# A change to a kernel

A Trainium2 kernel in raw Bass. Each change is traced through the code before it is run; then its result is given, and at the end why.

## The inputs

From the reference program:

~~~python
kernel_name = 'mk_adaln_d1_jaxref_r8_20db4c'
~~~

The reference program's inputs, by name, type and shape:

~~~text
L0_attn_x: float32 [4, 1024, 128]
L0_attn_in_ln_w: float32 [128]
L0_attn_in_ln_b: float32 [128]
L0_attn_q_ln_w: float32 [128]
L0_attn_q_ln_b: float32 [128]
L0_attn_k_ln_w: float32 [128]
L0_attn_k_ln_b: float32 [128]
L0_attn_out_ln_w: float32 [128]
L0_attn_out_ln_b: float32 [128]
L0_attn_W_in: float32 [128, 512]
L0_attn_W_out: float32 [256, 128]
L0_attn_Wq: float32 [128, 256]
L0_attn_bq: float32 [256]
L0_attn_Wk: float32 [128, 256]
L0_attn_bk: float32 [256]
L0_attn_smear_factor: float32 [16]
L0_attn_log_scale: float32 [16]
L0_ffn_Wg: float32 [8, 128]
L0_ffn_W1: float32 [8, 512, 128]
L0_ffn_b1: float32 [8, 512]
L0_ffn_W2: float32 [8, 128, 512]
L0_ffn_b2: float32 [8, 128]
L0_c: float32 [4, 128]
L0_wmod: float32 [128, 768]
~~~

## The kernel

This version passes the check below. Parts that the changes do not touch are left out, as marked.

~~~python
import math
from contextlib import ExitStack
import numpy as np
import concourse.bass as bass
from concourse import mybir
F32 = mybir.dt.float32
BF16 = mybir.dt.bfloat16
I32 = mybir.dt.int32
U32 = mybir.dt.uint32
ALU = mybir.AluOpType
ACT = mybir.ActivationFunctionType
AX = mybir.AxisListType
B, L, D = 4, 1024, 128
P = 128
NC = L // P
NT = B * NC
DE = 256
H = 16
DH = DE // H
HD = H // 2
E, HID = 8, 512
VW = DH + 1
HV = 8 * VW
EPS = 1e-5
BEHIND = 2
AHEAD = 2
REGION = B * L + P
XROWS = E * REGION + P
XW = D + 2
FT = (2 * B * L + E * (P - 1)) // P
RING = 8
AFF = 8
KNOWN = 6
FT1 = -(-(2 * B * P * KNOWN - E * (P - 1)) // P)
FT2 = FT - FT1
SEG = 2 * E
C_ID = 0
C_PM = C_ID + P
C_WQ = C_PM + 2
C_BM = C_WQ + P
C_LAM = C_BM + 2 * HV
C_WK = C_LAM + 2
C_TRI = C_WK + HD
C_ONE = C_TRI + P
C_IOTA = C_ONE + P
C_REG = C_IOTA + E
C_TAU = C_REG + E
C_ROW = C_TAU + FT
C_PAD = C_ROW + 2 * B
C_MASK = C_PAD + 1
C_N = C_MASK + H * P
SM_C = 0
SM_COL = SM_C + B
SM_HV = SM_COL + 6
SM_WG = SM_HV + 2 * H
SM_B1 = SM_WG + E
SM_N = SM_B1 + 4 * E
def slot(h):
    return 4 * (h % 8 // 2) + 2 * (h // 8) + h % 2
# ... lines 60 to 74 left out
        own = (t // DH)[:, None] == np.arange(8)[None, :].repeat(VW, 1)
# ... lines 76 to 88 left out
def until(eng, sem, value):
    if isinstance(value, int) and value <= 0:
        return
    eng.wait_ge(sem, value)
def build(nc, x, small, weights, rows, W_out, W1T, W2T, b2, wmod, consts, out):
    ctx = ExitStack()
    with ctx:
        def sb(name, shape, dt=F32):
            return ctx.enter_context(nc.sbuf_tensor(name, shape, dt))
        def psum(name, banks=1):
            return ctx.enter_context(nc.psum_tensor(name, [P, banks * 512], F32))
        def sem(name):
            return ctx.enter_context(nc.semaphore(name))
# ... lines 102 to 104 left out
        cst = sb("cst", [P, C_N])
        ident = cst[:, C_ID:C_ID + P]
# ... lines 107 to 119 left out
        deps = sb("deps", [P, H])
# ... lines 121 to 127 left out
        st = sb("st", [P, B, 6])
        mv = sb("mv", [P, AHEAD, B, 2])
        seen = sb("seen", [P, 3])
        seen_a = sb("seen_a", [P, 3])
        euler = sb("euler", [P, B])
        ve = sb("ve", [P, AHEAD, B])
        rstd = sb("rstd", [P, AHEAD, B])
        work = sb("work", [P, 4, B, D])
        ya, yb, sq, zt = (work[:, i, :, :] for i in range(4))
        qk = sb("qk", [P, 2 * DE])
        mx = sb("mx", [P, 2 * H])
        ex = sb("ex", [P, 2 * DE])
        sm = sb("sm", [P, 2, 2 * H])
        rs = sb("rs", [P, H])
        rk = sb("rk", [P, 2, H])
        k1 = sb("k1", [P, DE])
        k2 = sb("k2", [P, DE])
        kf = sb("kf", [P, 2, DE])
        kp = sb("kp", [P, B, DE])
        kw = sb("kw", [P, P])
        vs = sb("vs", [P, 2, H, VW])
        ps_ = sb("ps_", [P, B, DE])
        ep = sb("ep", [P, B, DE])
        qeo = sb("qeo", [P, 2, 2, 2, P])
        qT = sb("qT", [P, 2, 2 * P])
        qw = sb("qw", [P, 2, P])
        kT = sb("kT", [P, 2, P])
        Pm = sb("Pm", [P, H, P])
        state = sb("state", [P, B, H, 32])
        own_kv = sb("own_kv", [P, H, VW])
        oT = sb("oT", [P, 4, P])
        den = sb("den", [P, 2, H])
        epsq = sb("epsq", [P, 2, H])
        av = sb("av", [P, DE])
        gg = sb("gg", [P, DE])
        gT = sb("gT", [P, 2, P])
        nst = sb("nst", [P, 4, 6])
        nmv = sb("nmv", [P, 4, 2])
        nve = sb("nve", [P, 4])
        nmean = sb("nmean", [P, 4])
        nrs = sb("nrs", [P, 4])
        nshift = sb("nshift", [P, 4])
        nt = sb("nt", [P, 4, D])
        np_ = sb("np", [P, 3, D])
        aff = y_all[:, 4:4 + 3 * AFF, :].rearrange("p (u k) d -> p u k d", k=3)
# ... lines 173 to 216 left out
        def plan(width):
            nonlocal plan_at
            plan_at += width
            return wmod_sb[0:1, plan_at - width:plan_at]
# ... lines 221 to 224 left out
        cum2 = plan(4 * SEG).rearrange("p (i e) -> p i e", e=SEG)
        pad_i = cB[0:1, 3, 0:E + 1].bitcast(I32)
        xt = state[:, :, :, :].rearrange("p b h w -> p (b h w)")[:, 0:RING * XW].rearrange("p (u w) -> p u w", u=RING)
        ys = kp[:, :, :].rearrange("p b (u d) -> p (b u) d", d=D)
        X = nc.dram_tensor("expert_in", (XROWS, XW), F32).ap()
        Y = nc.dram_tensor("expert_out", (2 * NT * P, D), F32).ap()
        SS = psum("SS", 2)
        S0, S1 = SS[:, 0:512], SS[:, 512:]
        PA, PV, TD, TA, O, M = (psum(n) for n in ("PA", "PV", "TD", "TA", "O", "M"))
        S = (S0, S1)
        names = ("w w_k w_c w_mod w_modr w_mask w_out w_wo x_in0 x_in1 x_in2 sigE sigR ce cr cb mp mc mcb mg fold bp bc1 half_ok g1 "
                 "a_st a_mv a_ve a_rs a_y a_m a_st2 a_mv2 a_ve2 a_rs2 a_z a_zT a_za "
                 "pqk pvp mx vv vp d e ep1 sp sum r rk eq k2 ka kb k1 kf kw tq tk qT qt qw kt sc pm o u s1 st "
                 "oc g dn av gg tg gt y yc "
                 "b_out n_st n_mv n_ve n_rs n_yt n_xt n_x n_at n_zt n_pr n_af n_zT n_za "
                 "ww wb init c_r c_hT c_hs c_lg c_l c_m8 c_i8 c_if c_pk "
                 "c_us c_gap c_e2 c_w c_ps c_pl c_cnt c_di c_id c_sc0 c_sc1 c_sc2 "
                 "tile meta padd "
                 "f_xp f_xT f_ws f_m1 f_h f_m2 f_yb f_y o_v o_x "
                 + " ".join(f"f_xt{u} f_sc{u}" for u in range(RING)) + " " + " ".join(f"o_ld{c}" for c in range(NC)))
        s = {n: sem("s_" + n) for n in names.split()}
        block = ctx.enter_context(nc.Block())
        def bcast(ap, n):
            return ap.unsqueeze(2).to_broadcast([ap.shape[0], ap.shape[1], n])
        def expert_of(eng, t):
            at = meta_i[0:1, 1, t:t + 1] if isinstance(t, int) else meta_i[0:1, 1, bass.ds(t, 1)]
            return eng.value_load(at, min_val=0, max_val=E - 1)
        def tiles(n):
            every = ((0, n - 3, 0, "x"), (1, n - 2, 0, "y"), (2, n + 8, 4 * AHEAD, "a"), (3, n + 7, 4 * AHEAD, "z"))
            return [(i, m, m - lo, k) for i, m, lo, k in every if lo <= m < NT]
        def norms(n):
            return sum(len(tiles(i)) for i in range(n + 1))
        def affine_range(n):
            these = [i for i, _, _, _ in tiles(n) if i < 3]
            return (these[0], these[-1] + 1) if these else None
        def norm_input(i, m):
            if i == 3:
                return aff[:, (m - 3) % AFF, 2, :]
            return y_all[:, m % 4, :] if i == 1 else x_all[:, m, :]
        def h_tile(m):
            return aff[:, m % AFF, 0, :]
        def h_chunk(g):
            return aff[:, 4 * g % AFF:4 * g % AFF + 4, 0, :]
        def routed(c):
            return not isinstance(c, int) or c >= BEHIND
        def z_there(n):
            return not isinstance(n, int) or 4 * AHEAD <= n + 6 < NT
        def carried(n):
            return min(n, NT - B)
        heads = lambda ap: ap.rearrange("p (h f) -> p h f", f=DH)
        def outputs(c):
            if c < NC // 2:
                return y_all[:, 8 * c:8 * c + 8, :]
            at = 8 * (c - NC // 2) * D
            return w1T[:, at:at + 2 * B * D].rearrange("p (r d) -> p r d", d=D)
        def output(c, choice):
            return outputs(c).rearrange("p (b k) d -> p b k d", k=2)[:, :, choice, :]
        @block.sync
        def _(sp):
            def load_x(c):
                sp.dma_start(x_all[:, 4 * c:4 * c + 4, :],
                             x[:, c * P:(c + 1) * P, :].rearrange("b p d -> p b d")).then_inc(s[f"x_in{min(c, AHEAD)}"], 16)
            load_x(0)
            sp.dma_start(wraw[:, :], weights).then_inc(s["w"], 16)
            sp.dma_start(cst[:, 0:C_MASK], consts[:, 0:C_MASK]).then_inc(s["w_k"], 16)
            load_x(1)
            sp.dma_start(bqk[:, :], rows[:, 0:2 * DE]).then_inc(s["w_k"], 16)
            sp.dma_start(cst[:, C_MASK:], consts[:, C_MASK:]).then_inc(s["w_mask"], 16)
            sp.dma_start(wo_sb[:, :, :], W_out.rearrange("(h k) d -> k h d", h=2)).then_inc(s["w_wo"], 16)
            sp.dma_start(rowst[:, :], rows[:, 2 * DE:]).then_inc(s["w_out"], 16)
            for c in range(2, NC):
                load_x(c)
            def shift(c, b):
                n = c * 4 + b
                done = n + 1
                until(sp, s["k2"], done)
                sp.dma_start(kp[1:113, b, :], k2[0:112, :]).then_inc(s["ka"], 16)
                sp.dma_start(kp[113:128, b, :], k2[112:127, :]).then_inc(s["ka"], 16)
                if c < NC - 1:
                    until(sp, s["kf"], done)
                    sp.dma_start(kp[0:1, b, :], k2[127:128, :]).then_inc(s["kb"], 16)
            for b in range(B):
                shift(0, b)
# ... lines 308 to 313 left out
            def fetch(t):
                r = sp.value_load(meta_i[0:1, 0, t:t + 1], min_val=0, max_val=XROWS - P)
                u, turn = t % RING, t // RING
                until(sp, s[f"f_sc{u}"], 16 * turn)
                sp.dma_start(xt[:, u, :], X[bass.ds(r, P), :]).then_inc(s[f"f_xt{u}"], 16)
            sp.wait_ge(s["meta"], 1)
            sp.wait_ge(s["o"], NT)
            sp.wait_ge(s["st"], 2 * (NT - B))
            for i in range(2):
                sp.wait_ge(s[f"c_sc{i}"], 128 * KNOWN // 2)
# ... lines 324 to 337 left out
        def _(act):
# ... lines 339 to 345 left out
            act.activation(hexp[:, :], hv[:, 0, :], ACT.Exp, scale=-1.0).then_inc(s["sigE"], 1)
            act.activation(deps[:, :], hv[:, 1, :], ACT.Exp, scale=2.0).then_inc(s["sigE"], 1)
            act.wait_ge(s["mp"], 1)
            act.copy(mod[:, 0:2, 0:2 * D], S0[:, :].rearrange("p (b d) -> p b d", b=2)).then_inc(s["mc"], 1)
            act.wait_ge(s["w_k"], 32)
            def take_rest(b):
                act.wait_ge(s["mp"], b + 3)
                act.copy(mod[:, b, 2 * D:], (O, M, S0, S1)[b][:, :]).then_inc(s["mcb"], 1)
            def first_z(c):
                act.wait_ge(s["a_zT"], c + 1)
                act.activation(zT_all[:, c * 512:(c + 1) * 512], TA[:, :], ACT.Identity, bias=1.0).then_inc(s["a_za"], 1)
            def exponential(n):
                until(act, s["d"], n + 1)
                until(act, s["tq"], n)
                until(act, s["k1"], n)
                until(act, s["sum"], n)
                act.activation(ex[:, :], qk[:, :], ACT.Exp).then_inc(s["e"], 1)
            def values(n, b):
                until(act, s["pvp"], n + 1)
                until(act, s["u"], carried(n - 1))
                until(act, s["o"], n - 1)
                act.copy(vs[:, b % 2, :, 0:DH], heads(PV[:, 0:DE])).then_inc(s["vv"], 1)
                until(act, s["sp"], n - 3)
                act.copy(ps_[:, b, :], PV[:, DE:]).then_inc(s["vp"], 1)
                act.activation(ep[:, b, :], PV[:, DE:], ACT.Tanh, scale=0.5).then_inc(s["vp"], 1)
                until(act, s["vp"], 2 * n + 2)
                act.activation(ep[:, b, :], ep[:, b, :], ACT.Identity, bias=1.0).then_inc(s["ep1"], 1)
            def keys(n):
                until(act, s["tk"], n + 1)
                until(act, s["sc"], 4 * n)
                act.copy(kT[:, :, :], TD[:, 2 * P:].rearrange("p (i t) -> p i t", i=2)).then_inc(s["kt"], 1)
            def outputs_T(n):
                until(act, s["o"], n + 1)
                until(act, s["g"], n)
                act.copy(oT[:, :, :], O[:, :]).then_inc(s["oc"], 1)
            def queries(n, b):
                until(act, s["tq"], n + 1)
                until(act, s["qw"], n - 1)
                until(act, s["o"], n - 1)
                act.copy(qT[:, b % 2, :], TD[:, 0:2 * P]).then_inc(s["qT"], 1)
                until(act, s["qT"], n + 1)
                for par in range(2):
                    act.activation(qeo[:, b % 2, :, par, :], qT[:, b % 2, :].rearrange("p (i t) -> p i t", i=2), ACT.Copy,
                                   scale=cst[:, C_PM + par:C_PM + par + 1]).then_inc(s["qt"], 1)
            def normalise(n):
                until(act, s["n_rs"], 2 * n + 2)
                until(act, s["n_pr"], n)
                for i, m, count, k in tiles(n):
                    if k == "z":
                        until(act, s["n_zT"], count)
                    act.activation(nt[:, i, :], norm_input(i, m), ACT.Identity, bias=nshift[:, i:i + 1],
                                   scale=nrs[:, i:i + 1]).then_inc(s[f"n_{k}t"], 1)
            def take_h(g):
                until(act, s["c_hT"], g + 1)
                act.copy(hTs, PV[:, :]).then_inc(s["c_hs"], 1)
            def rows_of(g):
                until(act, s[f"c_sc{g % 2}"], 128 * (g // 2))
                until(act, s["n_af"], 4 * g + 7)
                act.copy(rows_at[g % 2][:, :, :, 0:D],
                         h_chunk(g).unsqueeze(2).to_broadcast([P, B, 2, D])).then_inc(s["c_r"], 1)
            def weigh(g):
                until(act, s["c_gap"], g + 1)
                act.activation(e2[:, :], gap[:, :], ACT.Exp).then_inc(s["c_e2"], 1)
# ... lines 409 to 455 left out
            def pad_region(e):
                r = act.value_load(pad_i[0:1, e:e + 1], min_val=0, max_val=XROWS - P)
                act.dma_start(X[bass.ds(r, P), :], pad[:, :]).then_inc(s["padd"], 16)
# ... lines 459 to 467 left out
            def expert(t):
                u = t % RING
                e = expert_of(act, t)
                until(act, s["f_m1"], t + 1)
                until(act, s["f_m2"], t - 1)
                for k in range(4):
                    act.activation(hT[:, u % 2, k, :], S[u % 2][:, k * P:(k + 1) * P], ACT.Gelu,
                                   bias=smallt[:, bass.ds(e * 4 + k + SM_B1, 1)]).then_inc(s["f_h"], 1)
# ... lines 476 to 498 left out
        def _(pool):
# ... lines 500 to 507 left out
            def keys(n):
                until(pool, s["rk"], n + 1)
                until(pool, s["kb"], min(n, NT - B) * 16)
                if n > NT - B:
                    until(pool, s["kf"], n)
                pool.tensor_tensor(heads(k2[:, :]), heads(ex[:, DE:]), bcast(rk[:, 1, :], DH),
                                   ALU.mult).then_inc(s["k2"], 1)
                until(pool, s["kf"], n)
                pool.tensor_tensor(heads(k1[:, :]), heads(ex[:, DE:]), bcast(rk[:, 0, :], DH),
                                   ALU.mult).then_inc(s["k1"], 1)
            def silu(n, b):
                until(pool, s["ep1"], n + 1)
                pool.tensor_tensor(ps_[:, b, :], ps_[:, b, :], ep[:, b, :], ALU.mult).then_inc(s["sp"], 1)
            def norm_power(n):
                lo, hi = tiles(n)[0][0], tiles(n)[-1][0] + 1
                until(pool, s["n_ve"], 2 * n + 2)
                pool.tensor_tensor(nrs[:, lo:hi], nve[:, lo:hi], half[:, lo:hi], ALU.pow).then_inc(s["n_rs"], 1)
                until(pool, s["n_rs"], 2 * n + 1)
                pool.tensor_tensor(nshift[:, lo:hi], nmean[:, lo:hi], nrs[:, lo:hi], ALU.mult).then_inc(s["n_rs"], 1)
            on = lambda k, lo=0: not isinstance(k, int) or lo <= k < NT
            def affine_products(n, b):
                if (span := affine_range(n)) is None:
                    return
                lo, hi = span
                for i, m, count, k in tiles(n):
                    if k != "z":
                        until(pool, s[f"n_{k}t"], count + 1)
                pool.tensor_tensor(np_[:, lo:hi, :], nt[:, lo:hi, :], grow[:, b, lo:hi, :], ALU.mult).then_inc(s["n_pr"], 1)
# ... lines 536 to 550 left out
            def send(g, i):
                at, choice, b = g % 2, i // B, i % B
                if i == 0:
                    until(pool, s["c_di"], g + 1)
                landed = s["c_sc2"] if g >= KNOWN else s[f"c_sc{at}"]
                pool.indirect_dma_start(
                    X, bass.IndirectOffsetOnAxis(ap=desti[:, at, choice, b:b + 1], axis=0),
                    rows_at[at][:, b, choice, :], None).then_inc(landed, 16)
            SENDS = {0: (0, 1, 2), 1: (3, 4, 5), 2: (6, 7)}
            def sends(c, b):
                if c > 0 and routed(c - 1):
                    for i in SENDS.get(b, ()):
                        send(c - 1 - BEHIND, i)
                if c == NC - 1 and b == 3:
                    for i in range(6):
                        send(KNOWN - 1, i)
            def gate(n, b):
                until(pool, s["av"], n + 1)
                until(pool, s["sp"], n + 1)
                until(pool, s["tg"], n)
                pool.tensor_tensor(gg[:, :], av[:, :], ps_[:, b, :], ALU.mult).then_inc(s["gg"], 1)
            def step(c, b):
# ... lines 573 to 576 left out
                if c < NC - 1:
                    until(pool, s["kf"], n + 1)
                    until(pool, s["u"], n)
                    pool.tensor_tensor(heads(kw[:, :]), heads(kf[:, b % 2, 0:P]), bcast(cst[:, C_WK:C_WK + HD], DH),
                                       ALU.mult).then_inc(s["kw"], 1)
                if n > 0:
                    gate(n - 1, (b - 1) % B)
# ... lines 584 to 603 left out
            def weigh(g):
                until(pool, s["c_gap"], g + 1)
                pool.tensor_tensor(e2[:, :], euler[:, :], gap[:, :], ALU.pow).then_inc(s["c_e2"], 1)
            def scatter(t):
                u = t % RING
                until(pool, s["f_y"], t + 1)
                pool.indirect_dma_start(
                    Y, bass.IndirectOffsetOnAxis(ap=xt[:, u, D + 1:D + 2].bitcast(I32), axis=0),
                    ys[:, u, :], None, bounds_check=2 * NT * P - 1, oob_is_err=False).then_inc(s[f"f_sc{u}"], 16)
            for i in range(6):
                send(NC - 2, i)
# ... lines 615 to 627 left out
        def _(dve):
            dve.memset(vs[:, :, :, :], 1.0).then_inc(s["g1"], 1)
            dve.memset(state[:, :, :, :], 0.0).then_inc(s["g1"], 1)
            def layernorm_sums(c, source, st_done, mv_done, ve_done):
                for b in range(B):
                    dve.bn_stats(st[:, b, :], source(b)).then_inc(s[st_done], 1)
                dve.wait_ge(s[st_done], c * 4 + 4)
                for b in range(B):
                    dve.bn_aggr(mv[:, c, b, :], st[:, b, :]).then_inc(s[mv_done], 1)
                dve.wait_ge(s[mv_done], c * 4 + 4)
                dve.tensor_scalar_add(ve[:, c, :], mv[:, c, :, 1], EPS).then_inc(s[ve_done], 1)
            def first_norm(c, dst):
                dve.wait_ge(s["a_rs"], c + 1)
                for b in range(B):
                    dve.tensor_scalar(dst[:, b, :], x_all[:, c * 4 + b, :], mv[:, c, b, 0:1], rstd[:, c, b:b + 1],
                                      ALU.subtract, ALU.mult).then_inc(s["a_y"], 1)
            def modulate_chunk(c, src):
                dve.wait_ge(s["a_y"], c * 4 + 4)
                dve.tensor_tensor(yb[:, :, :], src[:, :, :], mod[:, :, D:2 * D], ALU.mult).then_inc(s["a_m"], 1)
                dve.wait_ge(s["a_m"], 2 * c + 1)
                dve.tensor_tensor(src[:, :, :], yb[:, :, :], mod[:, :, 0:D], ALU.add).then_inc(s["a_m"], 1)
                dve.wait_ge(s["a_m"], 2 * c + 2)
                layernorm_sums(c, lambda b: src[:, b, :], "a_st2", "a_mv2", "a_ve2")
            def second_norm(c, src):
                dve.wait_ge(s["a_rs2"], c + 1)
                until(dve, s["a_zT"], c)
                for b in range(B):
                    dve.tensor_scalar(zt[:, b, :], src[:, b, :], mv[:, c, b, 0:1], rstd[:, c, b:b + 1],
                                      ALU.subtract, ALU.mult).then_inc(s["a_z"], 1)
# ... lines 657 to 660 left out
            dve.wait_ge(s["cr"], 1)
            dve.reciprocal(cE[:, :], cR[:, :]).then_inc(s["cr"], 1)
            dve.wait_ge(s["cr"], 2)
            dve.wait_ge(s["w_c"], 16)
            dve.tensor_tensor(cS[:, :], cE[:, :], cT, ALU.mult).then_inc(s["cr"], 1)
            dve.wait_ge(s["cr"], 3)
            dve.tensor_copy(cB[:, :, :], bcast(cS[:, :], P)).then_inc(s["cb"], 1)
            first_norm(0, ya)
            dve.wait_ge(s["w"], 16)
# ... lines 670 to 679 left out
            dve.wait_ge(s["sigE"], 2)
            dve.tensor_scalar_add(sig[:, 0, :], hexp[:, :], 1.0).then_inc(s["sigR"], 1)
            dve.wait_ge(s["sigR"], 1)
            dve.reciprocal(sig[:, 1, :], sig[:, 0, :]).then_inc(s["sigR"], 1)
            dve.wait_ge(s["sigR"], 2)
            dve.tensor_scalar(sig[:, 0, :], sig[:, 1, :], -1.0, 1.0, ALU.mult, ALU.add).then_inc(s["sigR"], 1)
            dve.tensor_scalar_mul(deps[:, :], deps[:, :], EPS).then_inc(s["sigR"], 1)
            second_norm(0, ya)
            dve.wait_ge(s["bp"], 1)
# ... lines 689 to 693 left out
                dve.scalar_tensor_tensor(w, src[:, :], 1.0 / D, w, ALU.mult, ALU.add).then_inc(s["bc1"], 1)
            dve.wait_ge(s["x_in1"], 16)
            layernorm_sums(1, lambda b: x_all[:, 4 + b, :], "a_st", "a_mv", "a_ve")
            first_norm(1, sq)
            def front1(n, b):
                until(dve, s["pqk"], n + 1)
                dve.tensor_reduce(mx[:, :], heads(PA[:, :]), AX.X, ALU.max).then_inc(s["mx"], 1)
                until(dve, s["mx"], n + 1)
                until(dve, s["e"], n)
                dve.tensor_tensor(heads(qk[:, :]), heads(PA[:, :]), bcast(mx[:, :], DH), ALU.subtract).then_inc(s["d"], 1)
            def front2(n, b):
                until(dve, s["e"], n + 1)
                dve.tensor_reduce(sm[:, b % 2, :], heads(ex[:, :]), AX.X, ALU.add).then_inc(s["sum"], 1)
                until(dve, s["sum"], n + 1)
                dve.reciprocal(rs[:, :], sm[:, b % 2, H:]).then_inc(s["r"], 1)
                until(dve, s["r"], n + 1)
                until(dve, s["k1"], n)
                dve.tensor_tensor(rk[:, :, :], sig[:, :, :], rs[:, :].unsqueeze(1).to_broadcast([P, 2, H]),
                                  ALU.mult).then_inc(s["rk"], 1)
            def query_sums(n, b):
                until(dve, s["sum"], n + 1)
                until(dve, s["dn"], 2 * (n - 1))
                dve.tensor_tensor(epsq[:, b % 2, :], deps[:, :], sm[:, b % 2, 0:H], ALU.mult).then_inc(s["eq"], 1)
            def front3(n, b):
                until(dve, s["k1"], n + 1)
                until(dve, s["ka"], n * 32 + 32)
                until(dve, s["kb"], n * 16 - 48)
                if isinstance(n, int) and n == 0:
                    dve.wait_ge(s["half_ok"], 3)
                until(dve, s["u"], carried(n - 1))
                until(dve, s["tk"], n - 1)
                dve.tensor_tensor(kf[:, b % 2, :], k1[:, :], kp[:, b, :], ALU.add).then_inc(s["kf"], 1)
            def back(n, b):
                until(dve, s["g"], n + 1)
                until(dve, s["eq"], n + 1)
                G = M[:, :].rearrange("p (h w) -> p h w", w=32)
                dve.tensor_tensor(den[:, 0, :], G[:, :, DH], epsq[:, b % 2, :], ALU.add).then_inc(s["dn"], 1)
                until(dve, s["dn"], 2 * n + 1)
                dve.reciprocal(den[:, 1, :], den[:, 0, :]).then_inc(s["dn"], 1)
                until(dve, s["dn"], 2 * n + 2)
                until(dve, s["gg"], n)
                dve.tensor_tensor(heads(av[:, :]), G[:, :, 0:DH], bcast(den[:, 1, :], DH), ALU.mult).then_inc(s["av"], 1)
            def queries(n, b):
                until(dve, s["qT"], n + 1)
                until(dve, s["o"], n - 1)
                dve.tensor_tensor(qw[:, b % 2, :], qT[:, b % 2, 0:P], cst[:, C_WQ:C_WQ + P], ALU.mult).then_inc(s["qw"], 1)
            def masked(n, pair):
                until(dve, s["sc"], n * 4 + 2 * pair + 2)
                until(dve, s["o"], n)
                lo = 8 * pair
                mask = cst[:, C_MASK + lo * P:C_MASK + (lo + 8) * P].rearrange("p (h i) -> p h i", i=P)
                dve.tensor_tensor(Pm[:, lo:lo + 8, :], SS[:, :].rearrange("p (h i) -> p h i", i=P), mask,
                                  ALU.mult).then_inc(s["pm"], 1)
            def carry(n, b):
                until(dve, s["s1"], n + 1)
                until(dve, s["o"], n + 1)
                for half_ in range(2):
                    own = state[:, b, 8 * half_:8 * half_ + 8, 0:VW]
                    dve.scalar_tensor_tensor(own, own, cst[:, C_LAM + half_:C_LAM + half_ + 1],
                                             own_kv[:, 8 * half_:8 * half_ + 8, :], ALU.mult, ALU.add).then_inc(s["st"], 1)
            def products(n):
                until(dve, s["u"], n + 1)
                until(dve, s["st"], 2 * n)
                dve.tensor_tensor(own_kv[:, :, :], M[:, 0:2 * HV].rearrange("p (h w) -> p h w", w=VW),
                                  cst[:, C_BM:C_BM + 2 * HV].rearrange("p (h w) -> p h w", w=VW),
                                  ALU.mult).then_inc(s["s1"], 1)
            def affine(n, b):
                lo, hi = affine_range(n)
# ... lines 762 to 770 left out
                until(dve, s["n_x"], min(n - 2, NT - 1))
                dve.tensor_tensor(aff[:, at, lo:hi, :], np_[:, lo:hi, :], move[:, b, lo:hi, :], ALU.add).then_inc(s["n_af"], 1)
                if n - 2 < NT:
                    until(dve, s["n_af"], n + 1)
                    xm = x_all[:, n - 2, :]
                    dve.tensor_tensor(xm, xm, aff[:, at, 1, :], ALU.add).then_inc(s["n_x"], 1)
            def step(c, b):
                n = c * 4 + b
                nxt = (b + 1) % B
                masked(n, 0)
                if n > 0:
                    back(n - 1, (b - 1) % B)
                if n + 1 < NT:
                    query_sums(n + 1, nxt)
                if b == 1 and c == NC - 1:
                    rank(c - BEHIND)
                masked(n, 1)
                if n + 2 < NT:
                    front1(n + 2, (b + 2) % B)
                if n + 1 < NT:
                    queries(n + 1, nxt)
                    front3(n + 1, nxt)
                if 0 < n <= NT - B:
                    carry(n - 1, (b - 1) % B)
                if c < NC - 1:
                    products(n)
# ... lines 797 to 853 left out
            def take_logits(g):
                until(dve, s["c_lg"], g + 1)
                dve.tensor_copy(lg[:, :, :].rearrange("p b e -> p (b e)"), PV[:, 0:B * E]).then_inc(s["c_l"], 1)
            def rank(g):
                until(dve, s["c_l"], g + 1)
                for b in range(B):
                    dve.max(m8[:, b, :], lg[:, b, :]).then_inc(s["c_m8"], 1)
                until(dve, s["c_m8"], g * 4 + 4)
                dve.tensor_tensor(gap[:, :], m8[:, :, 1], m8[:, :, 0], ALU.subtract).then_inc(s["c_gap"], 1)
# ... lines 863 to 875 left out
            def take_places(g):
                until(dve, s["c_ps"], g + 1)
                dve.tensor_tensor(posb[:, :, :], PV[:, 0:B * E].rearrange("p (b e) -> p b e", e=E),
                                  count[:, :].unsqueeze(1).to_broadcast([P, B, E]), ALU.add).then_inc(s["c_pl"], 1)
                until(dve, s["c_pl"], 5 * g + 1)
                dve.tensor_tensor(count[:, :], count[:, :], PV[:, B * E:(B + 1) * E], ALU.add).then_inc(s["c_cnt"], 1)
            def settle(g):
# ... lines 883 to 885 left out
                dve.tensor_tensor(posr[:, :, :], posb[:, :, :],
                                  cst[:, C_REG:C_REG + E].unsqueeze(1).to_broadcast([P, B, E]), ALU.add).then_inc(s["c_pl"], 1)
                until(dve, s[f"c_sc{g % 2}"], 128 * (g // 2))
                until(dve, s["c_w"], 3 * g + 1)
                dve.reciprocal(rows[:, :, 0, D], e3[:, :]).then_inc(s["c_w"], 1)
                dve.tensor_copy(rows[:, :, :, D + 1].bitcast(I32), ids[:, :, :]).then_inc(s["c_id"], 1)
                until(dve, s["c_pl"], 5 * g + 2)
# ... lines 893 to 897 left out
                until(dve, s["c_id"], g + 1)
                dve.tensor_scalar_add(ids[:, :, :], ids[:, :, :], float(2 * B))
                until(dve, s["c_pl"], 5 * g + 4)
                dve.tensor_reduce(dest[:, :, :], prod[:, :, :, :], AX.X, ALU.add).then_inc(s["c_pl"], 1)
                until(dve, s["c_pl"], 5 * g + 5)
                until(dve, s["c_w"], 3 * g + 3)
                until(dve, s["c_r"], g + 1)
                dve.tensor_copy(desti[:, g % 2, :, :], dest[:, :, :]).then_inc(s["c_di"], 1)
            dve.wait_ge(s["g1"], 2)
            front1(0, 0)
            modulate_chunk(1, sq)
            front2(0, 0)
            query_sums(0, 0)
            for i, dst in enumerate((grow, move)):
                dve.tensor_copy(dst[:, :, 2, :], mod[:, :, (1 - i) * D:(2 - i) * D]).then_inc(s["init"], 1)
            second_norm(1, sq)
            dve.memset(count[:, :], 0.0).then_inc(s["init"], 1)
            dve.tensor_copy(ids[:, :, :].rearrange("p b c -> p (b c)"), cst[:, C_ROW:C_ROW + 2 * B]).then_inc(s["init"], 1)
            dve.tensor_copy(tri[:, :], cst[:, C_TRI:C_TRI + P]).then_inc(s["init"], 1)
            dve.tensor_copy(one[:, :], cst[:, C_ONE:C_ONE + P]).then_inc(s["init"], 1)
            queries(0, 0)
            front1(1, 1)
            front3(0, 0)
            front2(1, 1)
            dve.wait_ge(s["x_in2"], 16 * (NC - AHEAD))
            dve.wait_ge(s["w_mask"], 16)
            dve.wait_ge(s["init"], 6)
            for c in range(NC):
                for b in range(B):
                    step(c, b)
                    if c == 0 and b == 0:
# ... lines 929 to 931 left out
                        dve.memset(pad[:, 0:D + 1], 0.0).then_inc(s["init"], 1)
                        dve.tensor_copy(pad[:, D + 1:].bitcast(I32), cst[:, C_PAD:C_PAD + 1]).then_inc(s["init"], 1)
                        dve.memset(pad_i[:, :], E * REGION).then_inc(s["init"], 1)
                        dve.memset(base[:, SEG:], float(E * REGION)).then_inc(s["init"], 1)
                        dve.wait_ge(s["mg"], 18)
            tau = cst[0:1, C_TAU:C_TAU + FT]
            def first_list():
# ... lines 939 to 956 left out
                dve.tensor_tensor(gn1[:, :, :], ge1[:, :, :], jump1[:, :].unsqueeze(1).to_broadcast([1, FT1, E]),
                                  ALU.mult).then_inc(s["tile"], 1)
                dve.tensor_reduce(meta[:, 0, 0:FT1], ge1[:, :, :], AX.X, ALU.add).then_inc(s["tile"], 1)
                dve.wait_ge(s["tile"], 14)
                dve.tensor_reduce(meta[:, 1, 0:FT1], gn1[:, :, :], AX.X, ALU.add).then_inc(s["tile"], 1)
                dve.tensor_scalar_min(meta_i[:, 1, 0:FT1], meta[:, 0, 0:FT1], float(E - 1)).then_inc(s["tile"], 1)
                dve.wait_ge(s["tile"], 16)
# ... lines 964 to 967 left out
            def second_list(part):
                done_at = lambda k: dve.wait_ge(s["tile"], 17 + k)
                if part == 0:
                    dve.wait_ge(s["c_cnt"], NC)
                    dve.tensor_tensor(pad_f[:, :], count[0:1, :], cst[0:1, C_REG:C_REG + E], ALU.add).then_inc(s["tile"], 1)
                    dve.tensor_scalar_add(upto[:, 0:E], known[:, :], float(P - 1)).then_inc(s["tile"], 1)
                    dve.tensor_scalar_add(upto[:, E:], count[0:1, :], float(P - 1)).then_inc(s["tile"], 1)
# ... lines 975 to 1009 left out
                if part == 4:
                    dve.tensor_tensor(gn2[:, :, :], ge2[:, :, :], jump2[:, :].unsqueeze(1).to_broadcast([1, FT2, SEG]),
                                      ALU.mult).then_inc(s["tile"], 1)
                    dve.tensor_reduce(meta[:, 0, FT1:], ge2[:, :, :], AX.X, ALU.add).then_inc(s["tile"], 1)
                    done_at(27)
                if part == 5:
                    dve.tensor_reduce(meta[:, 1, FT1:], gn2[:, :, :], AX.X, ALU.add).then_inc(s["tile"], 1)
                    dve.tensor_scalar(meta[:, 2, FT1:], meta[:, 0, FT1:], float(E), -float(E), ALU.is_ge,
                                      ALU.mult).then_inc(s["tile"], 1)
# ... lines 1019 to 1030 left out
            def stage_weights(t):
                u = t % RING
                until(dve, s["f_m1"], t - 3)
                dve.tensor_copy(w1s[:, u % 4, :], w1T[:, bass.ds(experts[t] * HID, HID)]).then_inc(s["f_ws"], 1)
            def stage_rows(t):
                u = t % RING
                until(dve, s["f_xp"], t + 1)
                dve.tensor_copy(xT[:, u % 4, :], (TA, TD)[u % 2][:, 0:P]).then_inc(s["f_xT"], 1)
            def gated(t):
                u, turn = t % RING, t // RING
                until(dve, s["f_m2"], t + 1)
                until(dve, s[f"f_sc{u}"], 16 * turn)
                dve.tensor_tensor(ys[:, u, :], (O, M)[u % 2][:, 0:D], b2_bc[:, bass.ds(experts[t] * D, D)],
                                  ALU.add).then_inc(s["f_yb"], 1)
                if t + 4 == FT1:
                    dve.wait_ge(s["meta"], 3)
                if t + 4 < FT:
                    experts[t + 4] = expert_of(dve, t + 4)
                until(dve, s["f_yb"], t + 1)
                dve.tensor_scalar_mul(ys[:, u, :], ys[:, u, :], xt[:, u, D:D + 1]).then_inc(s["f_y"], 1)
# ... lines 1051 to 1059 left out
            dve.wait_ge(s["ww"], 32)
            dve.wait_ge(s["pvp"], NT)
            for t in range(4):
                experts[t] = expert_of(dve, t)
# ... lines 1064 to 1108 left out
        def _(pe):
# ... lines 1110 to 1123 left out
            def first_transposes(c):
                pe.wait_ge(s["a_z"], c * 4 + 4)
                until(pe, s["a_za"], c)
                for b in range(B):
                    ins = pe.transpose(TA[:, b * P:(b + 1) * P], zt[:, b, :], ident)
                ins.then_inc(s["a_zT"], 1)
            pe.wait_ge(s["w_k"], 32)
            first_transposes(0)
            def h_transposes(g):
                until(pe, s["n_af"], 4 * g + 7)
                for b in range(B):
                    ins = pe.transpose(PV[:, b * P:(b + 1) * P], h_tile(4 * g + b), ident)
                ins.then_inc(s["c_hT"], 1)
            def logits(g):
                until(pe, s["c_hs"], g + 1)
                for b in range(B):
                    ins = pe.matmul(PV[:, b * E:(b + 1) * E], hTs[:, b * P:(b + 1) * P], wgT[:, :], start=True, stop=True)
                ins.then_inc(s["c_lg"], 1)
            def places(g):
                until(pe, s["c_us"], g + 1)
                for b in range(B + 1):
                    for a in range(min(b + 1, B)):
                        ins = pe.matmul(PV[:, b * E:(b + 1) * E], (tri if a == b else one)[:, :],
                                        used[:, a * E:(a + 1) * E], start=a == 0, stop=a == min(b, B - 1))
                ins.then_inc(s["c_ps"], 1)
            def front_qk(n, b):
                until(pe, s["d"], n)
                pe.matmul(PA[:, :], zT_all[:, n * P:(n + 1) * P], wcat[:, 0:512], start=True, stop=True).then_inc(s["pqk"], 1)
            def front_vp(n, b):
                until(pe, s["vp"], 2 * n)
                pe.matmul(PV[:, :], zT_all[:, n * P:(n + 1) * P], wcat[:, 512:], start=True, stop=True).then_inc(s["pvp"], 1)
            def queries(n):
                until(pe, s["e"], n + 1)
                until(pe, s["qT"], n)
                for i in range(2):
                    ins = pe.transpose(TD[:, i * P:(i + 1) * P], ex[:, i * P:(i + 1) * P], ident)
                ins.then_inc(s["tq"], 1)
            def scores(n, b, j):
                until(pe, s["pm"], n * 2 + j // 2)
                if isinstance(n, int) and n == 0 and j == 0:
                    pe.wait_ge(s["mcb"], B)
                r = 32 * j
                for half_ in range(2):
                    ins = pe.matmul(S[j % 2][:, half_ * 256:(half_ + 1) * 256], kT[r:r + 32, half_, :],
                                    qeo[r:r + 32, b % 2, half_, :, :], start=True, stop=True)
                ins.then_inc(s["sc"], 1)
            def values(n, b, j):
                until(pe, s["pm"], n * 2 + j % 2 + 1)
# ... lines 1172 to 1179 left out
                rhs = qT[:, b % 2, P:] if half_ else qw[:, b % 2, :]
                pe.matmul(oj, lhsT, rhs, start=True, stop=False, skip_group_check=True)
                for i in range(4):
                    h = 4 * j + i
                    ins = pe.matmul(oj[32 * i:32 * i + VW, :], vs[:, b % 2, h, :], Pm[:, slot(h), :],
                                    start=False, stop=True, tile_position=(0, 32 * i), skip_group_check=True)
                if j == 3:
                    ins.then_inc(s["o"], 1)
            def g_back(n):
                until(pe, s["oc"], n + 1)
                until(pe, s["s1"], carried(n + 1))
                until(pe, s["av"], n)
                for j in range(4):
                    ins = pe.transpose(M[:, j * P:(j + 1) * P], oT[:, j, :], ident)
                ins.then_inc(s["g"], 1)
            def t_gate(n):
                until(pe, s["gg"], n + 1)
                until(pe, s["yc"], n)
                if z_there(n + 1):
                    until(pe, s["n_zt"], n)
                    pe.transpose(TA[:, 384:512], nt[:, 3, :], ident).then_inc(s["n_zT"], 1)
                for i in range(2):
                    ins = pe.transpose(TA[:, i * P:(i + 1) * P], gg[:, i * P:(i + 1) * P], ident)
                ins.then_inc(s["tg"], 1)
            def out_proj(n):
                until(pe, s["gt"], n + 1)
                if z_there(n + 1):
                    until(pe, s["n_za"], n)
                for i in range(2):
                    ins = pe.matmul(TA[:, 256:256 + D], gT[:, i, :], wo_sb[:, i, :], start=i == 0, stop=i == 1)
                ins.then_inc(s["y"], 1)
            def keys(n, b):
                until(pe, s["kf"], n + 1)
                until(pe, s["qT"], n + 1)
                until(pe, s["kt"], n)
                for i in range(2):
                    ins = pe.transpose(TD[:, (2 + i) * P:(3 + i) * P], kf[:, b % 2, i * P:(i + 1) * P], ident)
                ins.then_inc(s["tk"], 1)
            def products(n, b):
                until(pe, s["kw"], n + 1)
                until(pe, s["av"], n)
                for i in range(2):
                    ins = pe.matmul(M[:, i * HV:(i + 1) * HV], kf[:, b % 2, P:] if i else kw[:, :],
                                    vs[:, b % 2, 8 * i:8 * i + 8, :], start=True, stop=True)
                ins.then_inc(s["u"], 1)
# ... lines 1225 to 1274 left out
            for b in range(B):
                pe.matmul((O, M, S0, S1)[b][:, :], cB[:, b, :], wmod_sb[:, 2 * D:], start=True, stop=True).then_inc(s["mp"], 1)
            queries(0)
            front_qk(1, 1)
            keys(0, 0)
            front_vp(1, 1)
            for c in range(NC):
                for b in range(B):
                    step(c, b)
            pe.wait_ge(s["vp"], 2 * NT)
            pe.wait_ge(s["c_cnt"], KNOWN)
            h_transposes(NC - 2)
# ... lines 1287 to 1296 left out
            def x_transpose(t):
                u = t % RING
                until(pe, s[f"f_xt{u}"], 16 * (t // RING) + 16)
                until(pe, s["f_xT"], t - 1)
                pe.transpose((TA, TD)[u % 2][:, 0:P], xt[:, u, 0:D], ident).then_inc(s["f_xp"], 1)
            def up(t):
                u = t % RING
                until(pe, s["f_xT"], t + 1)
                until(pe, s["f_ws"], t + 1)
                until(pe, s["f_h"], 4 * (t - 1))
                for k in range(4):
                    ins = pe.matmul(S[u % 2][:, k * P:(k + 1) * P], w1s[:, u % 4, k * P:(k + 1) * P], xT[:, u % 4, :],
                                    start=True, stop=True)
                ins.then_inc(s["f_m1"], 1)
            def down(t):
                e, u = expert_of(pe, t), t % RING
                until(pe, s["f_h"], 4 * (t + 1))
                until(pe, s["f_yb"], t - 1)
                y = (O, M)[u % 2][:, 0:D]
                for k in range(4):
                    ins = pe.matmul(y, hT[:, u % 2, k, :], w2T[:, bass.ds(e * HID + k * P, P)], start=k == 0, stop=k == 3)
                ins.then_inc(s["f_m2"], 1)
# ... lines 1319 to 1340 left out
def kernel(**inputs):
# ... lines 1342 to 1362 left out
    for name, a in laid.items():
        a = _np.ascontiguousarray(a)
        arrays[f"in_{name}_dram"] = a
        args.append(nc.dram_tensor(f"in_{name}_dram", a.shape, _mybir.dt.from_np(a.dtype), kind="ExternalInput").ap())
    out = nc.dram_tensor("out_0_dram", (B, L, D), F32, kind="ExternalOutput").ap()
# ... lines 1368 to 1371 left out
~~~

## The check

Each version is built for the chip and then run in the instruction-level simulator with its race detector on. The run must end, and the outputs must be finite and agree with the reference within bounds. A version can fail by a data race, a semaphore race, a deadlock, NaN or inf, wrong values, a read of memory that it has not written, or a refusal by the build. The simulator fills memory that was never written with NaN and refuses most reads of bytes that still belong to an earlier tile.

## Change 1, to the kernel above

~~~diff
--- before.py
+++ after.py
@@ -137,7 +137,8 @@
         qk = sb("qk", [P, 2 * DE])
         mx = sb("mx", [P, 2 * H])
         ex = sb("ex", [P, 2 * DE])
-        sm = sb("sm", [P, 2, 2 * H])
+        sm = sb("sm", [P, H])
+        epsk = sb("epsk", [P, HD])
         rs = sb("rs", [P, H])
         rk = sb("rk", [P, 2, H])
         k1 = sb("k1", [P, DE])
@@ -156,8 +157,7 @@
         state = sb("state", [P, B, H, 32])
         own_kv = sb("own_kv", [P, H, VW])
         oT = sb("oT", [P, 4, P])
-        den = sb("den", [P, 2, H])
-        epsq = sb("epsq", [P, 2, H])
+        den = sb("den", [P, H])
         av = sb("av", [P, DE])
         gg = sb("gg", [P, DE])
         gT = sb("gT", [P, 2, P])
@@ -234,7 +234,7 @@
         S = (S0, S1)
         names = ("w w_k w_c w_mod w_modr w_mask w_out w_wo x_in0 x_in1 x_in2 sigE sigR ce cr cb mp mc mcb mg fold bp bc1 half_ok g1 "
                  "a_st a_mv a_ve a_rs a_y a_m a_st2 a_mv2 a_ve2 a_rs2 a_z a_zT a_za "
-                 "pqk pvp mx vv vp d e ep1 sp sum r rk eq k2 ka kb k1 kf kw tq tk qT qt qw kt sc pm o u s1 st "
+                 "pqk pvp mx vv vp d e ep1 sp sum eps r rk k2 ka kb k1 kf kw tq tk qT qt qw kt sc pm o u s1 st "
                  "oc g dn av gg tg gt y yc "
                  "b_out n_st n_mv n_ve n_rs n_yt n_xt n_x n_at n_zt n_pr n_af n_zT n_za "
                  "ww wb init c_r c_hT c_hs c_lg c_l c_m8 c_i8 c_if c_pk "
@@ -380,8 +380,7 @@
                 act.copy(oT[:, :, :], O[:, :]).then_inc(s["oc"], 1)
             def queries(n, b):
                 until(act, s["tq"], n + 1)
-                until(act, s["qw"], n - 1)
-                until(act, s["o"], n - 1)
+                until(act, s["g"], n - 1)
                 act.copy(qT[:, b % 2, :], TD[:, 0:2 * P]).then_inc(s["qT"], 1)
                 until(act, s["qT"], n + 1)
                 for par in range(2):
@@ -703,17 +702,14 @@
                 dve.tensor_tensor(heads(qk[:, :]), heads(PA[:, :]), bcast(mx[:, :], DH), ALU.subtract).then_inc(s["d"], 1)
             def front2(n, b):
                 until(dve, s["e"], n + 1)
-                dve.tensor_reduce(sm[:, b % 2, :], heads(ex[:, :]), AX.X, ALU.add).then_inc(s["sum"], 1)
+                until(dve, s["r"], n)
+                dve.tensor_reduce(sm[:, :], heads(ex[:, DE:]), AX.X, ALU.add).then_inc(s["sum"], 1)
                 until(dve, s["sum"], n + 1)
-                dve.reciprocal(rs[:, :], sm[:, b % 2, H:]).then_inc(s["r"], 1)
+                dve.reciprocal(rs[:, :], sm[:, :]).then_inc(s["r"], 1)
                 until(dve, s["r"], n + 1)
                 until(dve, s["k1"], n)
                 dve.tensor_tensor(rk[:, :, :], sig[:, :, :], rs[:, :].unsqueeze(1).to_broadcast([P, 2, H]),
                                   ALU.mult).then_inc(s["rk"], 1)
-            def query_sums(n, b):
-                until(dve, s["sum"], n + 1)
-                until(dve, s["dn"], 2 * (n - 1))
-                dve.tensor_tensor(epsq[:, b % 2, :], deps[:, :], sm[:, b % 2, 0:H], ALU.mult).then_inc(s["eq"], 1)
             def front3(n, b):
                 until(dve, s["k1"], n + 1)
                 until(dve, s["ka"], n * 32 + 32)
@@ -725,18 +721,15 @@
                 dve.tensor_tensor(kf[:, b % 2, :], k1[:, :], kp[:, b, :], ALU.add).then_inc(s["kf"], 1)
             def back(n, b):
                 until(dve, s["g"], n + 1)
-                until(dve, s["eq"], n + 1)
                 G = M[:, :].rearrange("p (h w) -> p h w", w=32)
-                dve.tensor_tensor(den[:, 0, :], G[:, :, DH], epsq[:, b % 2, :], ALU.add).then_inc(s["dn"], 1)
-                until(dve, s["dn"], 2 * n + 1)
-                dve.reciprocal(den[:, 1, :], den[:, 0, :]).then_inc(s["dn"], 1)
-                until(dve, s["dn"], 2 * n + 2)
+                dve.reciprocal(den[:, :], G[:, :, DH]).then_inc(s["dn"], 1)
+                until(dve, s["dn"], n + 1)
                 until(dve, s["gg"], n)
-                dve.tensor_tensor(heads(av[:, :]), G[:, :, 0:DH], bcast(den[:, 1, :], DH), ALU.mult).then_inc(s["av"], 1)
+                dve.tensor_tensor(heads(av[:, :]), G[:, :, 0:DH], bcast(den[:, :], DH), ALU.mult).then_inc(s["av"], 1)
             def queries(n, b):
                 until(dve, s["qT"], n + 1)
                 until(dve, s["o"], n - 1)
-                dve.tensor_tensor(qw[:, b % 2, :], qT[:, b % 2, 0:P], cst[:, C_WQ:C_WQ + P], ALU.mult).then_inc(s["qw"], 1)
+                dve.tensor_tensor(qw[:, b % 2, :], TD[:, 0:P], cst[:, C_WQ:C_WQ + P], ALU.mult).then_inc(s["qw"], 1)
             def masked(n, pair):
                 until(dve, s["sc"], n * 4 + 2 * pair + 2)
                 until(dve, s["o"], n)
@@ -780,8 +773,6 @@
                 masked(n, 0)
                 if n > 0:
                     back(n - 1, (b - 1) % B)
-                if n + 1 < NT:
-                    query_sums(n + 1, nxt)
                 if b == 1 and c == NC - 1:
                     rank(c - BEHIND)
                 masked(n, 1)
@@ -907,7 +898,11 @@
             front1(0, 0)
             modulate_chunk(1, sq)
             front2(0, 0)
-            query_sums(0, 0)
+            own = cst[:, C_BM:C_BM + 2 * HV].rearrange("p (h w) -> p h w", w=VW)[:, :, DH]
+            dve.wait_ge(s["sigR"], 4)
+            dve.tensor_tensor(epsk[:, :], own[:, 0:HD], deps[:, 0:HD], ALU.mult).then_inc(s["eps"], 1)
+            for b in range(B):
+                dve.tensor_tensor(state[:, b, HD:, DH], own[:, HD:], deps[:, HD:], ALU.mult).then_inc(s["eps"], 1)
             for i, dst in enumerate((grow, move)):
                 dve.tensor_copy(dst[:, :, 2, :], mod[:, :, (1 - i) * D:(2 - i) * D]).then_inc(s["init"], 1)
             second_norm(1, sq)
@@ -1155,6 +1150,7 @@
             def queries(n):
                 until(pe, s["e"], n + 1)
                 until(pe, s["qT"], n)
+                until(pe, s["qw"], n)
                 for i in range(2):
                     ins = pe.transpose(TD[:, i * P:(i + 1) * P], ex[:, i * P:(i + 1) * P], ident)
                 ins.then_inc(s["tq"], 1)
@@ -1189,7 +1185,12 @@
                 until(pe, s["oc"], n + 1)
                 until(pe, s["s1"], carried(n + 1))
                 until(pe, s["av"], n)
-                for j in range(4):
+                until(pe, s["eps"], B + 1)
+                G = M[:, :].rearrange("p (h w) -> p h w", w=32)
+                pe.matmul(G[:, 0:HD, DH], qT[:, n % 2, 0:P], epsk[:, :], start=True, stop=False, skip_group_check=True)
+                for j in range(2):
+                    pe.matmul(M[:, j * P:(j + 1) * P], oT[:, j, :], ident, start=False, stop=True, skip_group_check=True)
+                for j in range(2, 4):
                     ins = pe.transpose(M[:, j * P:(j + 1) * P], oT[:, j, :], ident)
                 ins.then_inc(s["g"], 1)
             def t_gate(n):
~~~

### Trace

1. Hunks in order.
   - `sm` shrinks to `[P, H]`, `epsk [P, HD]` is new, `den` shrinks to `[P, H]`, `epsq` goes.
   - Semaphore `eq` is replaced by `eps`.
   - ACT `queries` drops its waits on `qw` and `o` and waits on `g` ≥ n-1.
   - `front2` sums only the k half of `ex`, with a new wait on `r`; `query_sums` and its calls go.
   - `back` takes the reciprocal of `G[:, :, DH]` directly, with one `dn` per trip.
   - DVE `queries` reads bank TD in place of `qT`.
   - The DVE preamble writes `epsk` and `state[:, b, HD:, DH]` (5 `eps` increments).
   - PE `queries` also waits on `qw` ≥ n.
   - PE `g_back` puts an epsilon matmul into bank M, then two accumulating identity matmuls, then two transposes.

2. Storage and names. Per partition, `sm` falls by 48 floats, `den` by 16 and `epsq` by 32, while `epsk` adds 8. Space shrinks, and the semaphore count is unchanged. No printed line still uses `eq`, `epsq` or `query_sums`.

3. Arithmetic of the denominator. Formerly it was G[h,16] + deps[h]·sum of exp(q) over head h. Heads 0..7 now use `qT[:, n % 2, 0:P]` as lhsT: 128 features (8 heads × 16) by 128 tokens. Against `epsk` [128, 8] the output is [128 tokens, 8]. `own[:, 0:HD]` is column 16 of each block of C_BM, which the printed `own = (t // DH)[:, None] == ...` makes a head indicator. The rest of `shape_constants` is left out. `qT` is copied from TD before the `qw` weighting, so the sum carries no decay, as required.

4. Do heads 8..15 get the same term? `state[:, b, HD:, DH]` starts at own·deps, and `values` multiplies state by `qT[:, b % 2, P:]` for `half_`, which is unweighted. Through `carry` the seed is multiplied by C_LAM column 1. That half has neither a WQ nor a WK weight, which is consistent only with a factor of 1. The first half does decay and accordingly gets its separate matmul. The printed state matmul has `start=True` with no condition on c, though its lhsT line is left out. The four batches are all seeded.

5. PSUM bits in M. The first matmul has `start=True` and writes columns 16, 48, ..., 240 on all four quadrants. The Trainium skill's PSUM page says this clears the bits of the whole bank on those quadrants and sets only the strided columns addressed. The j=0 matmul (columns 0..127, start=False) therefore adds at 16, 48, 80 and 112 and overwrites elsewhere; j=1 does the same for 128..255. The transposes cover 256..511. Clearing bits there leaves data alone, and the sums in 0..255 are already complete. Product `oT.T @ ident` equals the former transpose. Rows 17..31 of each 32 block come from zeroed state columns, so no unwritten value enters the sum.

6. Is the M bank free at that moment? `g_back(n)` waits on `oc` n+1, `s1` carried(n+1) and `av` n before its first new write. Products already in M have been consumed, and the previous `back` has finished. DVE reads only after `g` n+1, which is attached to the last transpose; matmuls complete in program order. Next `products` waits on `av`. No overlap remains.

7. Writes before reads for the new operands. `deps` is scaled by the fourth `sigR` increment, and the new `wait_ge(s["sigR"], 4)` covers it. C_BM lies in the consts DMA on `w_k`; `front1(0, 0)` precedes and waits on `pqk`, whose PE stream passed `w_k` ≥ 32. The state memset is closed by `g1` ≥ 2. `epsk` is covered by `eps` ≥ 5 = 1 + 4. State seeds reach PE `values(0)` through `pm`, incremented by `masked`, later on the strict FIFO DVE queue. `carry` comes later on that engine too, behind `s1` and `o`.

8. Reuse of `qT`. The new reader is `g_back(n)`, and the next writer of that slot is ACT `queries(n+2)`, which waits on `g` ≥ n+1, exactly the increment of `g_back(n)`. For n=0: queries(2) waits on 1. For n=29: queries(31) waits on 30. `g` implies `oc` and hence `o`, so the dropped `o` wait for `qeo` and the half-1 reader is subsumed. Dropped `qw` protected the DVE read of `qT`, which no longer exists.

9. DVE reading TD: could another engine use that bank meanwhile? `queries(n)` waits on `qT` n+1, so the ACT copy has ended. PE `keys(n)` writes TD only after `kf` n+1, from `front3(n)`, which follows on DVE. PE `queries(n+1)` waits on `qw` n+1 by the new line. ACT's earlier read of TD for `kT` of n-1 precedes scores(n-1), whose `sc` was waited on in `masked(n-1, 1)` before this read; the PE wait on `kt` before scores lies in a left-out part. Only one input is PSUM, which is legal for VectorE.

10. Can the new waits form a cycle? PE `queries(n+1)` wants `qw` n+1, from DVE step n-1. It already needed `e` n+2, hence `front1(n+1)` in the same DVE step, and `qT` n+1. DVE `queries(n)` follows that and needs only `qT` n+1 and an old `o`. At n=0 it needs `qw` 1, from the preamble's `queries(0, 0)`.

11. ACT `queries(m+1)` wants `g_back(m-1)`. On PE, `keys(m+1)` needs `kf` m+2, which sits after `back(m-1)` on DVE, so `g_back(m-1)` is already issued before `keys(m+1)`. On ACT, `outputs_T(m-1)` must precede `queries(m+1)`. The ACT step is left out; `outputs_T` feeds the early `back(m-1)` and needs only `o` m. No printed line shows the opposite order, so this stays a residual risk without a finding.

12. `sm` and `den` as single buffers. `r` ≥ n guards rewriting `sm`. Rewriting `den` at n follows `g` n+1, for which PE waited on `av` n, the previous reader. `dn` now counts n+1, matching one increment. `ex[:, 0:DE]` is protected by `tq` n in `exponential`, its k half by `sum` and `k1`.

13. Weighing. No printed line gives a fault. The riskiest access is the strided epsilon matmul that opens the bank M accumulation, closed by `start=True` on it, `start=False` on the two identity matmuls, and the `s1`/`av` waits. Next is the TD read, closed by `until(pe, s["qw"], n)`. The ACT order of step 11 is the only open doubt. The forecast is a pass.

Verdict before the run: it passes the check (chance of passing: 77 in 100).

### Result

The version passed the check. It also gave the right result on a Trainium2 chip.

## Why change 1 passed

A near version failed with a data race:

~~~text
PsumBankConflict: PSUM bank conflict (core 0): Activation READ(TD) and the earlier DVE READ(TD) both use PSUM bank 4, partitions 0-31, and nothing orders them: the earlier instruction is DVE instruction #95 and engine Activation is only synchronized with DVE instructions through #90.
Prior Instruction I-7162 : DVE TensorTensor wait:S[s_tq]>=1 out=[dt.float32@qw_set:[[256, 128], [1, 128]]] in=[dt.float32@TD_set:[[512, 128], [1, 128]], dt.float32@cst_set+130:[[2940, 128], [1, 128]]] op=AluOpType.mult  update:S[s_qw]++1
Current Instruction I-1338 : ACT TensorCopy wait:S[s_tq]>=1 out=[dt.float32@qT_set:[[512, 128], [1, 256]]] in=[dt.float32@TD_set:[[512, 128], [1, 256]]]  update:S[s_qT]++1
~~~

From that version to this one:

~~~diff
--- before.py
+++ after.py
@@ -728,5 +728,5 @@
                 dve.tensor_tensor(heads(av[:, :]), G[:, :, 0:DH], bcast(den[:, :], DH), ALU.mult).then_inc(s["av"], 1)
             def queries(n, b):
-                until(dve, s["tq"], n + 1)
+                until(dve, s["qT"], n + 1)
                 until(dve, s["o"], n - 1)
                 dve.tensor_tensor(qw[:, b % 2, :], TD[:, 0:P], cst[:, C_WQ:C_WQ + P], ALU.mult).then_inc(s["qw"], 1)
@@ -1186,10 +1186,12 @@
                 until(pe, s["s1"], carried(n + 1))
                 until(pe, s["av"], n)
-                for j in range(4):
-                    pe.transpose(M[:, j * P:(j + 1) * P], oT[:, j, :], ident)
                 until(pe, s["eps"], B + 1)
                 G = M[:, :].rearrange("p (h w) -> p h w", w=32)
-                pe.matmul(G[:, 0:HD, DH], qT[:, n % 2, 0:P], epsk[:, :], start=False, stop=True,
-                          skip_group_check=True).then_inc(s["g"], 1)
+                pe.matmul(G[:, 0:HD, DH], qT[:, n % 2, 0:P], epsk[:, :], start=True, stop=False, skip_group_check=True)
+                for j in range(2):
+                    pe.matmul(M[:, j * P:(j + 1) * P], oT[:, j, :], ident, start=False, stop=True, skip_group_check=True)
+                for j in range(2, 4):
+                    ins = pe.transpose(M[:, j * P:(j + 1) * P], oT[:, j, :], ident)
+                ins.then_inc(s["g"], 1)
             def t_gate(n):
                 until(pe, s["gg"], n + 1)
~~~

The place most easily broken is the DVE read of bank TD that change 1 adds in `queries`: `TD[:, 0:P]` replaces `qT[:, b % 2, 0:P]`. ACT copies `TD[:, 0:2 * P]` from the same bank. The unchanged line `until(dve, s["qT"], n + 1)` keeps the two apart, because `qT` is incremented by that ACT copy.

The near version waited on `tq` there. Its message shows the pair: DVE I-7162 and ACT I-1338 both wait for `S[s_tq]>=1`, both read TD, and nothing orders them. The deciding rule comes from the message, and the Trainium skill's PSUM page agrees: two engines on one bank and quadrant collide, two reads included. By that page the near version would be likely to harm a chip run (not run there).

On the other side, `until(pe, s["qw"], n)` stops the next transposes from overwriting TD before the DVE read ends. ACT's later `kT` copy needs `tk`, which follows `kf`, issued after this read on DVE.

In bank M, the epsilon matmul has `start=True` and the two identity matmuls `start=False`, so columns 16, 48, ..., 240 accumulate and the rest of 0 to 255 is overwritten; the transposes then touch only columns 256 to 511.

The trace in hindsight. The forecast was right. Step 9 decided it: "so the ACT copy has ended".

Step 11 is false in "needs only `o` m": `outputs_T(m-1)` also waits on `g` ≥ m-1, which `g_back(m-2)` supplies.

Step 13 is false in "Next is the TD read, closed by `until(pe, s["qw"], n)`": that line orders only the PE overwrite; the ACT read is ordered by `until(dve, s["qT"], n + 1)`.

Steps 3, 4, 5, 9 and 11 rested partly on left-out lines (`shape_constants`, `values`, the `kt` wait, the ACT step), and the factor of 1 in step 4 was inferred. The pass settles the ACT order left open in step 11 and the values within the check's bounds.

To carry over. When an edit moves an operand's read from an SBUF copy to its PSUM bank, check that the new read is ordered against every other engine on that bank, readers included: a wait shared with the copying engine does not order the two reads.
